# A change to a kernel

A Trainium2 kernel in Tile. Each change is traced through the code before it is run; then its result is given, and at the end why.

## The inputs

From the reference program:

~~~python
kernel_name = 'mk_adj_resnorm_d4_adj_512_889e3e'
~~~

The reference program's inputs, by name, type and shape:

~~~text
x: float32 [128, 128, 512]
adj: float32 [128, 128]
L0_gnn_weight: float32 [512, 512]
L0_gnn_bias: float32 [512]
L1_gnn_Wq: float32 [512, 512]
L1_gnn_Wk: float32 [512, 512]
L1_gnn_Wv: float32 [512, 512]
L2_gnn_W: float32 [512, 512]
L2_gnn_a: float32 [1024, 1]
L2_gnn_beta: float32 [1]
L3_gnn_b: float32 [128]
~~~

## The kernel

This version passes the check below. Parts that the changes do not touch are left out, as marked.

~~~python
from contextlib import ExitStack
import concourse.bass as bass
import concourse.tile as tile
from concourse import mybir
from concourse.masks import make_identity
from concourse._compat import with_exitstack
FP = mybir.dt.float32
AF = mybir.ActivationFunctionType
ALU = mybir.AluOpType
AX = mybir.AxisListType
EPS = 1e-5
ALPHA = 0.2
class InOrder:
    def __init__(self, tc, engine):
        self.tc, self.engine = tc, engine
    def __getattr__(self, name):
        op = getattr(self.engine, name)
        return lambda *args, **kw: self.tc.keep_in_program_order(op(*args, **kw))
@with_exitstack
def kernel_body(
    ctx: ExitStack,
# ... lines 22 to 29 left out
    w2: bass.AP,
# ... lines 31 to 34 left out
):
# ... lines 36 to 38 left out
    B, N, D = x.shape
    P = 128
    assert N == P and D % P == 0
    K = D // P
    Q = P // 32
    H = D // 2
    G = 4
    NG = B // G
    WARM = 8
    assert B % G == 0 and K == 4
# ... lines 49 to 55 stand in the diff
        return psum.tile([P, D], FP, tag="ps", name=name, bufs=2)
    def on_all(row, n):
        return bass.AP(tensor=row.tensor, offset=row.offset, ap=[[0, P], [1, n]])
    adj_sb = const.tile([P, P], FP)
    nc.sync.dma_start(adj_sb, adj)
    x1, x2, x3 = {}, {}, {}
    def load(g):
        x1[g] = data.tile([P, G, D], FP, tag="x1", name=f"x1_{g}", bufs=3)
        if g == 0:
            for b in range(G):
                nc.sync.dma_start(x1[g][:, b, :], x[b])
                if b == 1:
                    nc.sync.dma_start(bias_sb, on_all(bias0, D))
        else:
            sync.dma_start(x1[g], x[g * G : (g + 1) * G].rearrange("b n d -> n b d"))
    bias_sb = const.tile([P, D], FP)
    load(0)
    w0_sb = const.tile([P, K, D], FP)
    nc.scalar.dma_start(w0_sb, w0.rearrange("(k p) f -> p k f", p=P))
    wq_sb = work.tile([P, K, D], FP, tag="tv", name="wq_sb")
    nc.sync.dma_start(wq_sb, wq.rearrange("(k p) f -> p k f", p=P))
    wk_sb = work.tile([P, K, D], FP, tag="c", name="wk_sb")
    nc.sync.dma_start(wk_sb, wk.rearrange("(k p) f -> p k f", p=P))
    wv_sb = work.tile([P, K, D], FP, tag="xB", name="wv_sb")
    nc.sync.dma_start(wv_sb, wv.rearrange("(k p) f -> p k f", p=P))
    w2_sb = const.tile([P, K, D], FP)
    nc.sync.dma_start(w2_sb, w2.rearrange("(k p) f -> p k f", p=P))
    a_sb = data.tile([P, 2, D], FP, tag="x3", name="a_sb", bufs=1)
    nc.sync.dma_start(a_sb.rearrange("p s d -> p (s d)"), on_all(a2, 2 * D))
    beta_sb = const.tile([P, 1], FP)
    nc.sync.dma_start(beta_sb, on_all(beta, 1))
    b3_sb = const.tile([P, 1], FP)
    nc.sync.dma_start(b3_sb, b3.rearrange("(p o) -> p o", o=1))
# ... lines 89 to 95 stand in the diff
    mhalf = const.tile([P, G], FP)
    dve.memset(mhalf, -0.5)
    adjT = const.tile([P, P], FP)
    pt = bank("p_adjT")
    pe.transpose(pt[:, :P], adj_sb, ident)
    dve.tensor_copy(adjT, pt[:, :P])
    warm = bank("p_warm")
    for i in range(WARM):
        pe.matmul(warm[:, :P], ident, ident, start=True, stop=True)
    adj_b = adj_sb[:, None, :].to_broadcast([P, G, P])
    adjT_b = adjT[:, None, :].to_broadcast([P, G, P])
    m_qk = const.tile([P, K, D], FP)
    wvT = const.tile([P, K, D], FP)
    wa = psum.tile([P, 2, D], FP, tag="wa", name="wa")
# ... lines 110 to 125 stand in the diff
            to, left, op, right = (
                (3, blk(1, 1), ALU.subtract, blk(0, 1)),
                (2, t[3], ALU.add, blk(0, 0)),
                (4, blk(1, 0), ALU.subtract, t[2]),
# ... lines 130 to 151 stand in the diff
        for e in range(K):
            pe.transpose(pv[:, e * P : (e + 1) * P], wv_sb[:, e, c * P : (c + 1) * P], ident)
        act.copy(wvT[:, c, :], pv)
    col = const.tile([P, 2, K], FP)
    def prepare_dots(k):
        for i in range(2):
            scr = work.tile([P, D], FP, tag="scr", name=f"scr_wa_{i}_{k}")
            dve.scalar_tensor_tensor(
                scr,
                w2_sb[:, k, :],
# ... lines 162 to 165 left out
                accum_out=col[:, i, k : k + 1],
            )
    def prepare_rows():
        for i in range(2):
            for k in range(K):
                pe.transpose(
                    wa[:, i, k * P : (k + 1) * P],
                    col[:, i, k : k + 1].to_broadcast([P, P]),
                    ident,
                )
    pieces = []
    def emit(at, f, *args):
        pieces.append((at, lambda: f(*args)))
    def each(at, f):
        for b in range(len(at)):
# ... lines 181 to 206 stand in the diff
        stats0=row(14.4, 0.4), norm0=[16.2], m=row(28, 1, 7), scores=row(36.5, 1),
        masked=[39.95], squares=[40.4], turn_rel=[40.3], move_rel=row(41.2, 0.1),
        v=row(42, 1, 7), attend=row(50.6, 1), residual=row(51.0, 1), squares1=row(51.4, 1),
        norm1=[55.5],
    )
    FIRST = {
        0: dict(EARLY, stats0=row(15.8, 0.02), norm0=[15.95], apply0=row(18.0, 0.1), turn=row(20.4, 0.3),
                dots=[57.8, 58.75, 59.9, 60.6], scale=[61.2], spread=[62.0], leaky=[62.3], weighted=[62.9],
                greatest=[64.0], exps=[64.05], divide=[65.05], turn_blocks_2=[65.6], move_2=[65.65]),
        1: dict(y=row(-9.5, 0.3), y_sums=row(-4.0, 0.1), y_w=row(7, 1, 7), stats0=row(14.4, 0.4), norm0=[16.2], attend=[49.7, 52.43, 53.65, 54.02], apply0=row(18.0, 0.1), turn=row(20.3, 0.3),
                x_sums=row(22.5, 0.5)),
    }
    LAST = {
        NG - 3: dict(
            exp=[0.8, 10.5, 13.0, 18.0], elu=[4.4, 12.3, 17.2, 20.9], norm2=[23.3],
            apply2=row(24.6, 0.8), squares3=row(28.0, 0.8), widen=[44.7, 54.9, 55.0, 59.3],
            top=[45.6, 58.77, 58.78, 61.05], norm3=[64.32], apply3=row(66.0, 0.8), store=[69.0],
        ),
        NG - 2: dict(
            scale=[4.2], apply1=row(4.5, 0.9), spread=[6.9], leaky=[7.4], weighted=[9.0],
            greatest=[11.5], exps=[12.2], divide=[14.6], turn_att=[18.35], with_beta=[19.6],
            gather=row(33.1, 0.9), z_sums=row(37.0, 0.05),
            z_w=[37.2, 38.9, 41.0, 42.7, 44.9, 46.6, 48.3], exp=[50.3, 51.0, 53.0, 57.0],
            elu=[51.95, 54.2, 58.8, 64.35], norm2=[66.6], apply2=row(67.9, 0.8),
            widen=[69.3, 70.2, 74.5, 77.3], top=[74.3, 74.9, 76.2, 77.7], stats3=row(75.7, 0.05),
# ... lines 232 to 238 stand in the diff
            norm1=[34.3], dots=row(34.4, 0.1), scale=[42.7], apply1=row(39.0, 0.8),
            spread=[44.0], leaky=[44.1], weighted=[45.6],
            greatest=[47.0], exps=row(48.0, 0.6), divide=row(48.7, 0.6),
            turn_att=row(49.2, 0.6), with_beta=row(49.7, 0.6), gather=[50.0, 50.9, 55.2, 59.6],
            z_w=[51.8, 56.1, 60.4, 63.9], exp=[55.3, 59.6, 63.9, 67.5],
            elu=[56.5, 62.0, 67.5, 70.9], norm2=[58.75, 64.3, 69.8, 73.2],
            apply2=[60.2, 65.8, 71.3, 74.7], widen=[67.45, 68.4, 73.4, 76.0],
            stats3=[61.1, 66.65, 74.1, 76.5], norm3=[62.0, 67.45, 74.2, 76.6],
            top=[69.86, 73.25, 75.5, 77.0],
            apply3=[70.9, 74.3, 76.4, 78.0], store=[71.8, 75.2, 77.3, 78.9],
# ... lines 249 to 251 left out
    LAST_M = 28.0 * (NG - 1) + 28
    def times(g):
        t = {key: [28.0 * g + v for v in at] for key, at in TABLE.items()}
        t.update({key: [28.0 * g + v for v in at] for key, at in FIRST.get(g, {}).items()})
        t.update({key: [LAST_M + v / SLOT for v in at] for key, at in LAST.get(g, {}).items()})
        return t
# ... lines 258 to 264 stand in the diff
            sums = work.tile([P, 3 + keep, 2, 2 * P], FP, tag=tag, name=f"s_{name}")
            s1, s2, s4 = (sums[:, i] for i in range(3))
            s3 = sums[:, 3] if keep else blk(1, 0)
            s["f"] = {1: blk(0, 0), 2: blk(0, 1), 3: s4, 4: blk(1, 1), 5: s1, 6: s2, 7: s3}
            pool.tensor_tensor(s1, blk(1, 0), blk(1, 1), ALU.add)
        emit(at[0], first)
# ... lines 271 to 289 stand in the diff
                pe.matmul(
                    p[:, j, :],
                    a[:, k, j * P : (j + 1) * P],
                    b[:, k, :],
                    start=(first and j == 0 and k == 0),
                    stop=(j == 1 and k == 1),
                    skip_group_check=True,
                )
    def by_columns(p, a, b, first):
        for c in range(2):
            for k in range(2):
                pe.matmul(
                    p[:, c, :],
                    b[:, k, c * P : (c + 1) * P],
                    a[:, k, :],
                    start=(first and c == 0 and k == 0),
                    stop=(c == 1 and k == 1),
# ... lines 307 to 338 stand in the diff
                    stop=True,
                    skip_group_check=True,
# ... lines 341 to 352 stand in the diff
        r = {}
        def fill(where):
# ... lines 355 to 366 stand in the diff
                begin()
            where = REGION[i]
            first = i in (1, 2, 5)
            if first and before is not None and where in before:
                first = False
            elif first:
                r[where] = region(where)
            mul(r[where], s["f"][i], bw[w][i], first)
        def out(i):
            p, dst = r[REGION[i]], c(*BLOCK[i])
            if fresh and i in (1, 6, 5, 4):
# ... lines 378 to 390 stand in the diff
                emit(at[n] - (0.7 if i == 5 else lead), fill, REGION[i])
            emit(at[n], step, i)
            emit(at[n] + 0.72, out, i)
    def rows_of(t):
        return lambda nh, ch: t()[:, 2 * nh : 2 * nh + 2, H * ch : H * ch + H]
    def stats(s, g, b, t):
        if b == 0:
            s["mv"] = small.tile([P, G, 2], FP, tag="mv", name=f"mv_{g}", bufs=6)
        st = small.tile([P, 6], FP, tag="st", name=f"st_{g}_{b}")
        dve.bn_stats(st, t)
        dve.bn_aggr(s["mv"][:, b, :], st)
    def sums_of(s, g):
        for key in ("add", "sq"):
            s[key] = small.tile([P, G], FP, tag=f"ln_{key}", name=f"{key}_{g}")
    def square(s, g, b, x):
        scr = work.tile([P, D], FP, tag="scr3", name=f"scr3_{g}_{b}")
        act.activation(scr, x, AF.Square, accum_out=s["sq"][:, b : b + 1])
    def norm(at, apply_at, s, g, t, from_sums=False):
        n = G // len(at)
        def spread(i):
            sl = slice(i * n, i * n + n)
            ve = small.tile([P, n], FP, tag=f"ve{n}", name=f"ve_{g}_{i}")
            if from_sums:
                m = small.tile([P, G, 1], FP, tag="mean", name=f"mean_{g}")
                s["mv"] = m
                m = m[:, :, 0]
                dve.tensor_scalar(m, s["add"], 1.0 / D, None, op0=ALU.mult)
                dve.tensor_scalar(
                    s["sq"], s["sq"], 1.0 / D, EPS, op0=ALU.mult, op1=ALU.add
                )
                dve.scalar_tensor_tensor(ve, m, -1.0, m, op0=ALU.mult, op1=ALU.mult)
                dve.tensor_tensor(ve, ve, s["sq"], ALU.add)
            else:
                dve.tensor_scalar(ve, s["mv"][:, sl, 1], EPS, None, op0=ALU.add)
            s["r", i] = small.tile([P, n], FP, tag=f"rstd{n}", name=f"rstd_{g}_{i}")
# ... lines 426 to 432 left out
        def apply(b):
            i, j = b // n, b % n
            act.activation(
# ... lines 436 to 439 left out
                scale=s["r", i][:, j : j + 1],
            )
        each(at, spread)
        for i in range(len(at)):
            emit(apply_at[i * n] - 0.1, shift, i)
        each(apply_at, apply)
    def layer0(g, t):
        s = {}
        def aggregate(b):
            if b == 0:
                s["yT"] = work.tile([P, K, G * P], FP, tag="aT_yz", name=f"yT_{g}")
            p = bank(f"p_y_{g}_{b}")
            for k in range(K):
                pe.matmul(
                    p[:, k * P : (k + 1) * P],
                    x1[g][:, b, k * P : (k + 1) * P],
                    adjT,
                    start=True,
                    stop=True,
                )
            act.copy(
                s["yT"][:, :, b * P : (b + 1) * P], p.rearrange("p (k n) -> p k n", k=K)
            )
        inner = g >= 2
# ... lines 464 to 470 stand in the diff
            by_rows,
            s,
            "0",
            rows_of(lambda: x1[g]),
            False,
            before=bias_halves,
            lead=4.4 if g == 0 else 0.7,
            inner=inner,
        )
        each(t["stats0"], lambda b: stats(s, f"0_{g}", b, x1[g][:, b, :]))
        norm(t["norm0"], t["apply0"], s, f"0_{g}", lambda: x1[g])
    def layer1(g, t):
        s = {}
        summed = g < NG - 1
        def turn_blocks(b):
            if b == 0:
                s["xB"] = work.tile([P, Q, K, G, P // Q], FP, tag="xB", name=f"xB_{g}")
                s["xT"] = work.tile([P, K, G * P], FP, tag="aT_x", name=f"xT_{g}")
            dve.transpose(
                s["xB"][:, :, :, b, :].rearrange("p q k u -> p k q u"),
                x1[g][:, b, :].rearrange("p (k q u) -> p k q u", k=K, q=Q),
            )
        def move(a):
            n = P // Q
            for q in range(Q):
                sync.dma_start(
                    s["xT"][q * n : (q + 1) * n].rearrange("p k (b n) -> p (k b) n", b=G)[
# ... lines 498 to 501 left out
        def turn(b):
            if b == 0:
                s["xT"] = work.tile([P, K, G * P], FP, tag="aT_x", name=f"xT_{g}")
            p = bank(f"p_xT_{g}_{b}")
            for k in range(K):
                pe.transpose(
                    p[:, k * P : (k + 1) * P], x1[g][:, b, k * P : (k + 1) * P], ident
                )
            act.copy(
                s["xT"][:, :, b * P : (b + 1) * P], p.rearrange("p (k n) -> p k n", k=K)
            )
        def begin_middle():
            s["tT"] = work.tile([P, K, G * P], FP, tag="tv", name=f"tT_{g}")
        def middle_block(nh, ch):
            return s["tT"][:, 2 * ch : 2 * ch + 2, 2 * P * nh : 2 * P * (nh + 1)]
        def scores(b):
            if b == 0:
                s["p"] = bank(f"p_rel_{g}")
            for k in range(K):
                pe.matmul(
                    s["p"][:, b * P : (b + 1) * P],
                    s["tT"][:, k, b * P : (b + 1) * P],
                    s["xT"][:, k, b * P : (b + 1) * P],
                    start=(k == 0),
# ... lines 526 to 544 stand in the diff
                    s["relB"][:, b // 2].rearrange("p q (u j) -> p q u j", j=2)[:, :, :, b % 2],
                    s["rel"][:, b, :].rearrange("p (q u) -> p q u", q=Q),
                )
        def turn_last():
            p = bank(f"p_relT_{g}")
            for b in range(G):
                pe.transpose(p[:, b * P : (b + 1) * P], s["rel"][:, b, :], ident)
            s["relT"] = work.tile([P, 2, 2 * P], FP, tag="relT", name=f"relT_{g}")
            act.copy(
# ... lines 554 to 556 left out
        def move_rel(a):
            n = P // Q
            for q in range(Q):
                sync.dma_start(
                    s["relT"][q * n : (q + 1) * n, :, 2 * a * n : 2 * (a + 1) * n],
                    s["relB"][a * n : (a + 1) * n, :, q, :],
                )
        def inverse():
            s["rn"] = small.tile([P, G], FP, tag="rn", name=f"rn_{g}")
            pool.tensor_tensor(s["rn"], s["n2"], mhalf, ALU.pow)
        def begin_values():
            s["v"] = work.tile([P, G, D], FP, tag="tv", name=f"v_{g}")
        def attend(b):
# ... lines 570 to 577 left out
        def residual(b):
            if b == 0:
                x2[g] = data.tile([P, G, D], FP, tag="x2", name=f"x2_{g}")
                if summed:
                    sums_of(s, f"1_{g}")
            dve.scalar_tensor_tensor(
# ... lines 584 to 588 left out
                op1=ALU.add,
                **(dict(accum_out=s["add"][:, b : b + 1]) if summed else {}),
            )
        def dots(b):
            if b == 0:
                s["d"] = small.tile([P, 2, G], FP, tag="d12", name=f"d12_{g}")
            for i in range(2):
                scr = work.tile([P, D], FP, tag="scr", name=f"scr_{g}_{b}_{i}")
                dve.scalar_tensor_tensor(
                    scr,
                    x2[g][:, b, :],
# ... lines 600 to 603 left out
                    accum_out=s["d"][:, i, b : b + 1],
                )
        def scale_dots():
            for i in range(2):
                dve.scalar_tensor_tensor(
# ... lines 609 to 613 left out
                    op1=ALU.add,
                )
            dve.tensor_tensor(
                s["d"], s["d"], s["r", 0][:, None, :].to_broadcast([P, 2, G]), ALU.mult
            )
            s12[g] = s["d"]
        if g < 2:
            each(t["turn"], turn)
        else:
# ... lines 623 to 629 stand in the diff
        each(t["scores"], scores)
        emit(t["masked"][0], masked)
        emit(t["squares"][0], squares)
        if g < NG - 1:
            emit(t["turn_rel"][0], turn_rel)
            each(t["move_rel"], move_rel)
        else:
            emit(t["turn_rel"][0], turn_last)
        emit(t["inverse"][0], inverse)
        product(
            t["v"], f"v_{g}", by_rows, s, "v", rows_of(lambda: s["v"]), True, begin_values,
            inner=inner,
        )
        each(t["attend"], attend)
        each(t["residual"], residual)
        if g == NG - 1:
            each(t["stats1"], lambda b: stats(s, f"1_{g}", b, x2[g][:, b, :]))
        each(t["dots"], dots)
        emit(t["scale"][0], scale_dots)
        if summed:
            each(t["squares1"], lambda b: square(s, f"1_{g}", b, x2[g][:, b, :]))
        norm(t["norm1"], t["apply1"], s, f"1_{g}", lambda: x2[g], summed)
    s12 = {}
    def layer2(g, t):
        s = {}
        late = g >= NG - 2
        summed = g < NG - 3
        def spread():
            if late or g == 0:
                p = bank(f"p_s2_{g}")
                for b in range(G):
                    pe.transpose(
                        p[:, b * P : (b + 1) * P],
                        s12[g][:, 1, b : b + 1].to_broadcast([P, P]),
                        ident,
                    )
                s["s2"] = p.rearrange("p (b n) -> p b n", b=G)
# ... lines 667 to 680 stand in the diff
                s12[g][:, 0, :, None].to_broadcast([P, G, P]),
                ALU.add,
            )
            dve.scalar_tensor_tensor(e, e, ALPHA, e, op0=ALU.mult, op1=ALU.max)
            s["e"] = e
        def weighted():
            pool.tensor_tensor(s["e"], s["e"], adj_b, ALU.mult)
        def greatest():
            s["nm"] = small.tile([P, G], FP, tag="nm", name=f"nm_{g}")
            dve.tensor_reduce(s["nm"], s["e"], AX.X, ALU.max, negate=True)
        def exps(i):
            if i == 0:
                s["sums"] = small.tile([P, G], FP, tag="sums", name=f"sums_{g}")
            for b in range(i * n, i * n + n):
                act.activation(
# ... lines 696 to 699 left out
                    accum_out=s["sums"][:, b : b + 1],
                )
        def divide(i):
            rs = small.tile([P, n], FP, tag=f"rs{n}", name=f"rs_{g}_{i}")
            dve.reciprocal(rs, s["sums"][:, i * n : i * n + n])
            if not late:
                for b in range(G):
                    e = s["e"][:, b, :]
                    dve.scalar_tensor_tensor(
                        e, e, rs[:, b : b + 1], beta_i, op0=ALU.mult, op1=ALU.add
                    )
                return
            e = s["e"][:, i * n : i * n + n, :]
# ... lines 713 to 721 stand in the diff
            if i == 0:
                s["eT"] = work.tile([P, G, P], FP, tag="eT", name=f"eT_{g}")
            dve.tensor_tensor(
                s["eT"][:, i * n : i * n + n, :],
                s["p", i].rearrange("p (b n) -> p b n", b=G)[:, i * n : i * n + n, :],
                beta_b[:, i * n : i * n + n, :],
# ... lines 728 to 734 stand in the diff
            )
        def move():
            m = P // Q
            blocks = dram.tile([P, Q, G * m], FP, tag="eB", name=f"eBd_{g}")
            sync.dma_start(blocks, s["eB"].rearrange("p q b u -> p q (b u)"))
            eT = work.tile([P, Q, G, m], FP, tag="eT", name=f"eT_{g}")
            for q in range(Q):
                sync.dma_start(
                    eT[q * m : (q + 1) * m].rearrange("p a b u -> p a (b u)"),
                    blocks.rearrange("(a j) q n -> q j a n", a=Q)[q],
                )
            s["eT"] = eT.rearrange("p a b u -> p b a u")
        def gather(b):
            if b == 0:
                s["zT"] = work.tile([P, K, G * P], FP, tag="aT_yz", name=f"zT_{g}")
            p = bank(f"p_z_{g}_{b}")
            for k in range(K):
                pe.matmul(
                    p[:, k * P : (k + 1) * P],
                    x2[g][:, b, k * P : (k + 1) * P],
# ... lines 755 to 757 left out
                )
            act.copy(
                s["zT"][:, :, b * P : (b + 1) * P], p.rearrange("p (k n) -> p k n", k=K)
            )
        def begin():
# ... lines 763 to 780 stand in the diff
                if g < NG - 2:
                    x3[g] = data.tile([P, G, D], FP, tag="x3", name=f"x3_{g}", bufs=1)
                elif g < NG - 1:
                    x3[g] = work.tile([P, G, D], FP, tag="tv", name=f"x3_{g}")
                else:
                    x3[g] = work.tile([P, G, D], FP, tag="xB", name=f"x3_{g}")
            x = x3[g][:, b, :]
            dve.scalar_tensor_tensor(
                x, s["c", b], 0.0, x2[g][:, b, :], op0=ALU.max, op1=ALU.add
            )
            if summed:
                if b == 0:
                    sums_of(s, f"2_{g}")
                dve.scalar_tensor_tensor(
                    x, s["m", b], 1.0, x, op0=ALU.min, op1=ALU.add,
                    accum_out=s["add"][:, b : b + 1],
                )
            else:
                dve.scalar_tensor_tensor(x, s["m", b], 1.0, x, op0=ALU.min, op1=ALU.add)
                stats(s, f"2_{g}", b, x)
        n = G // len(t["exps"])
        emit(t["spread"][0], spread)
        emit(t["leaky"][0], leaky)
        emit(t["weighted"][0], weighted)
        emit(t["greatest"][0], greatest)
        each(t["exps"], exps)
        each(t["divide"], divide)
        if late:
            each(t["turn_att"], turn_att)
            each(t["with_beta"], with_beta)
        else:
            emit(t["turn_blocks_2"][0], turn_blocks)
# ... lines 813 to 824 stand in the diff
        if summed:
            each([v + 0.7 for v in t["elu"]], lambda b: square(s, f"2_{g}", b, x3[g][:, b, :]))
        norm(t["norm2"], t["apply2"], s, f"2_{g}", lambda: x3[g], summed)
    def layer3(g, t):
        s = {}
        def widen(b):
            other = {
                (NG - 3, 1): "pi", (NG - 3, 2): "r12", (NG - 2, 0): "pi", (NG - 2, 1): "r12",
                (NG - 1, 3): "pi", (NG - 2, 3): "r12",
            }.get((g, b))
# ... lines 835 to 841 stand in the diff
                for key in ("sq", "sum", "top", "r"):
                    s[key] = small.tile([P, G], FP, tag=f"l3_{key}", name=f"{key}_{g}", bufs=2)
            scr = work.tile([P, D], FP, tag="scr3", name=f"scr3_{g}_{b}")
            act.activation(scr, x3[g][:, b, :], AF.Square, accum_out=s["sq"][:, b : b + 1])
        def top(b):
            x = x3[g][:, b, :]
            mx = small.tile([P, 1], FP, tag="mx", name=f"mx_{g}_{b}")
            dve.tensor_reduce(mx, s["a", b], AX.X, ALU.max)
            tp = s["top"][:, b : b + 1]
            act.activation(tp, mx, AF.Relu, bias=b3_sb)
            act.activation(x, x, AF.Identity, bias=tp, accum_out=s["sum"][:, b : b + 1])
        def spread(i):
            sl = slice(i * n, i * n + n)
            s["mean", i] = small.tile([P, n], FP, tag=f"l3_mean{n}", name=f"mean3_{g}_{i}")
            dve.tensor_scalar(s["mean", i], s["sum"][:, sl], -1.0 / D, None, op0=ALU.mult)
            d = small.tile([P, n], FP, tag=f"l3_d{n}", name=f"d3_{g}_{i}")
            dve.tensor_tensor(d, s["mean", i], s["top"][:, sl], ALU.add)
            dve.scalar_tensor_tensor(d, d, -1.0, d, op0=ALU.mult, op1=ALU.mult)
            dve.tensor_scalar(s["sq"][:, sl], s["sq"][:, sl], 1.0 / D, EPS, op0=ALU.mult, op1=ALU.add)
            dve.tensor_tensor(d, d, s["sq"][:, sl], ALU.add)
# ... lines 862 to 865 left out
        def apply(b):
            x = x3[g][:, b, :]
            act.activation(
# ... lines 869 to 872 left out
                scale=s["r"][:, b : b + 1],
            )
        def store(i):
# ... lines 876 to 883 left out
        def top_late(b):
            if b == 0:
                s["top"] = small.tile([P, G], FP, tag="l3_top", name=f"top_{g}", bufs=2)
# ... lines 887 to 890 left out
        def shift_late(i):
# ... lines 892 to 894 left out
            dve.tensor_tensor(m, s["mv"][:, sl, 0], s["top"][:, sl], ALU.add)
            dve.tensor_tensor(m, s["top"][:, sl], m, ALU.subtract)
            dve.tensor_tensor(m, m, s["r", i], ALU.mult)
        def apply_late(b):
            x = x3[g][:, b, :]
            act.activation(
# ... lines 901 to 904 left out
                scale=s["r", b // n][:, b % n : b % n + 1],
            )
        n = G // len(t["store"])
        each(t["widen"], widen)
        if g < NG - 2:
            squared = t.get("squares3", [v - 0.1 for v in t["widen"]])
            each(squared, squares)
            each(t["top"], top)
            each(t["norm3"], spread)
            for i in range(len(t["norm3"])):
                emit(t["apply3"][i * n] - 0.1, shift, i)
            each(t["apply3"], apply)
        else:
            each(t["stats3"], lambda b: stats(s, f"3_{g}", b, x3[g][:, b, :]))
            each(t["norm3"], spread_early)
            each(t["top"], top_late)
            for i in range(len(t["norm3"])):
                emit(t["top"][i * n + n - 1] + 0.01, shift_late, i)
            each(t["apply3"], apply_late)
        each(t["store"], store)
    emit(
        6.0,
        lambda: dve.tensor_tensor(
# ... lines 928 to 946 stand in the diff
    for _, f in sorted(pieces, key=lambda p: p[0]):
        f()
_INS = ['x', 'adj', 'L0_gnn_weight', 'L0_gnn_bias', 'L1_gnn_Wq', 'L1_gnn_Wk', 'L1_gnn_Wv',
        'L2_gnn_W', 'L2_gnn_a', 'L2_gnn_beta', 'L3_gnn_b']
_OUTS = [((128, 128, 512), 'float32')]
def kernel(**inputs):
# ... lines 953 to 958 left out
    arrays, args = {}, []
    for name in _INS:
        a = _np.ascontiguousarray(inputs[name])
        arrays[f"in_{name}_dram"] = a
        args.append(nc.dram_tensor(f"in_{name}_dram", a.shape, _mybir.dt.from_np(a.dtype), kind="ExternalInput").ap())
    for i, (shape, dtype) in enumerate(_OUTS):
        dt = _mybir.dt.from_np(_np.dtype(dtype))
        args.append(nc.dram_tensor(f"out_{i}_dram", shape, dt, kind="ExternalOutput").ap())
    with _tile.TileContext(nc) as tc:
        kernel_body(tc, *args)
# ... lines 969 to 971 left out
~~~

## The check

Each version is built for the chip and then run in the instruction-level simulator with its race detector on. The run must end, and the outputs must be finite and agree with the reference within bounds. A version can fail by a data race, a semaphore race, a deadlock, NaN or inf, wrong values, a read of memory that it has not written, or a refusal by the build. The simulator fills memory that was never written with NaN and refuses most reads of bytes that still belong to an earlier tile. Tile gives a tile its slot at its first write; tiles of one tag take their slots in the order in which the code first writes them, while other ready work may be reordered; a deadlock over slots is found when the kernel is built. The race detector takes semaphore waits and drains, with what follows from them, as order. Queue order serves between TensorE's matmuls and transposes, except in the row-tile case below; on another engine it does not order a compute instruction's write after an earlier compute instruction's read, whatever the distance. It also counts as data races, when nothing orders them, two engines on one PSUM bank and 32-partition quadrant, reads included; two matmuls from different row tiles of one tiling mode into one bank and quadrant; and two Pool instructions in which different Q7 cores both read or both write the same 16 partitions, the cores being counted from each operand's start partition. A wait on an engine's compute instruction covers its earlier compute instructions. Most reads of SBUF or PSUM bytes last written under another tensor's name are refused, padding included.

## Change 1, to the kernel above

~~~diff
--- before.py
+++ after.py
@@ -49,7 +49,7 @@
     const = ctx.enter_context(tc.tile_pool(name="const", bufs=1))
     data = ctx.enter_context(tc.tile_pool(name="data", bufs=2))
     work = ctx.enter_context(tc.tile_pool(name="work", bufs=1))
-    small = ctx.enter_context(tc.tile_pool(name="small", bufs=4))
+    small = ctx.enter_context(tc.tile_pool(name="small", bufs=3))
     psum = ctx.enter_context(tc.tile_pool(name="psum", bufs=1, space=bass.MemoryType.PSUM))
     dram = ctx.enter_context(tc.tile_pool(name="dram", bufs=2, space=bass.MemoryType.DRAM))
     def bank(name):
@@ -89,7 +89,7 @@
     bias_halves = {0: bias_sb[:, :H], 2: bias_sb[:, H:]}
     ident = const.tile([P, P], FP)
     make_identity(nc, ident)
-    for tag, n in (("r0", 2), ("r12", 1)):
+    for tag, n in (("r0", 1), ("r12", 1)):
         for i in range(n):
             r = psum.tile([P, 2, H], FP, tag=tag, name=f"first_{tag}_{i}", bufs=n)
             pe.matmul(r, ident, ident[:, None, :].to_broadcast([P, G, P]), start=True, stop=True)
@@ -110,16 +110,15 @@
     wa_sum = const.tile([P, 2], FP)
     beta_i = const.tile([P, P], FP)
     beta_b = beta_i[:, None, :].to_broadcast([P, G, P])
-    def weight_blocks(at, key, w, keep=0, tag=None):
+    def weight_blocks(at, key, w, tag=None, inner_at=None):
         def blk(kh, ch):
             return w[:, 2 * kh : 2 * kh + 2, H * ch : H * ch + H]
         t = {}
         def factor(i):
             if i == 0:
                 home, args = (const, {}) if tag is None else (data, dict(tag=tag))
-                u = home.tile([P, 3 + keep, 2, H], FP, name=f"t_{key}", **args)
-                t.update({2: u[:, 0], 3: u[:, 1], 4: u[:, 2]})
-                t[1] = u[:, 3] if keep else blk(0, 1)
+                u = home.tile([P, 3, 2, H], FP, name=f"t_{key}", **args)
+                t.update({1: blk(0, 1), 2: u[:, 0], 3: u[:, 1], 4: u[:, 2]})
                 bw[key] = {
                     1: blk(0, 0), 2: blk(1, 0), 3: blk(1, 1), 4: t[4], 5: t[1], 6: t[2], 7: t[3],
                 }
@@ -130,22 +129,23 @@
                 (1, blk(0, 1), ALU.subtract, blk(0, 0)),
             )[i]
             dve.tensor_tensor(t[to], left, right, op)
-        def inner():
-            b = blk(1, 0)
+        def inner(i):
+            b = bw[key][i]
             quad = {(k, c): b[:, k, c * P : (c + 1) * P] for k in range(2) for c in range(2)}
-            v = const.tile([P, 4, P], FP, name=f"u_{key}")
+            v = const.tile([P, 4, P], FP, name=f"u{i}_{key}")
             u = {2: v[:, 0], 3: v[:, 1], 4: v[:, 2], 1: v[:, 3]}
             dve.tensor_tensor(u[3], quad[1, 1], quad[0, 1], ALU.subtract)
             dve.tensor_tensor(u[2], u[3], quad[0, 0], ALU.add)
             dve.tensor_tensor(u[4], quad[1, 0], u[2], ALU.subtract)
             dve.tensor_tensor(u[1], quad[0, 1], quad[0, 0], ALU.subtract)
-            bw_inner[key] = {
+            bw_inner[key, i] = {
                 1: quad[0, 0], 2: quad[1, 0], 3: quad[1, 1], 4: u[4], 5: u[1], 6: u[2], 7: u[3],
             }
         for i in range(4):
             emit(at[i], factor, i)
-        if tag is None:
-            emit(at[3], inner)
+        for n, i in enumerate((2, 4)):
+            if inner_at is not None:
+                emit(inner_at[n], inner, i)
     bw, bw_inner = {}, {}
     def prepare_v(c):
         pv = bank(f"p_wv{c}")
@@ -181,26 +181,26 @@
             emit(at[b], f, b)
     def row(at, step, n=G):
         return [at + i * step for i in range(n)]
-    YS = 1.3
     TABLE = dict(
-        load=[-20], y=[0.74, 1.12, 3.36, 3.74], y_sums=[4.5, 5.0, 5.5, 8.0], y_w=row(6.66, 1, 7),
+        load=[-20], y=[0.749, 2.176, 3.506, 5.127], y_sums=[5.75, 6.3, 8.4, 9.3],
+        y_inner=[6.85, 7.73, 8.06, 8.95], y_w=row(6.651, 1, 7),
         stats0=[13.7, 14.05, 14.4, 14.7], norm0=[15.15], apply0=row(15.9, 0.33),
         turn=row(21.4, 1), turn_blocks=row(17.3, 0.5),
-        move=row(19.3, 0.1), x_sums=row(25.3, 0.5), m=row(28, 1, 7),
-        scores=[35.4, 35.78, 38.02, 38.4],
-        masked=[38.85], squares=[39.2], turn_rel=[39.1],
-        move_rel=row(39.8, 0.1), inverse=[41.0], v=row(41.3, 1, 7),
-        attend=[51.12, 52.43, 53.65, 54.02],
-        residual=[51.45, 52.8, 54.0, 54.4], squares1=[51.85, 53.2, 54.35, 54.8],
-        dots=[51.75, 53.1, 54.6, 55.6], norm1=[55.9], scale=[57.2],
+        move=row(19.3, 0.1), x_sums=row(25.3, 0.5), x_inner=row(27.3, 0.3), m=row(28, 1, 7),
+        scores=[35.4, 36.827, 38.157, 39.778],
+        masked=[40.2], squares=[40.6], turn_rel=[40.5],
+        move_rel=row(41.2, 0.1), inverse=[42.5], v=row(41.302, 1, 7),
+        attend=[51.22, 52.54, 54.14, 54.51],
+        residual=[51.6, 52.92, 54.5, 54.9], squares1=[52.0, 53.3, 54.9, 55.3],
+        dots=[51.9, 53.3, 54.95, 55.6], norm1=[56.1], scale=[57.2],
         apply1=row(65.4, 0.33),
-        spread=[57.3], leaky=[61.3], weighted=[62.6], greatest=[63.2], exps=[63.25],
+        spread=[57.3], leaky=[61.3], weighted=[63.2], greatest=[63.7], exps=[63.75],
         divide=[64.6], turn_att=[68.6], with_beta=[69.0], turn_blocks_2=[64.95], move_2=[65.0],
-        gather=[70.04, 70.42, 72.66, 73.04],
-        z_sums=row(73.9, 0.5), z_w=row(76.69, 1, 7), exp=[84.1, 84.9, 96.0, 99.2],
+        gather=[70.051, 71.478, 72.808, 74.429],
+        z_sums=row(75.0, 0.5), z_inner=[76.1, 76.4, 77.2, 77.5], z_w=row(76.69, 1, 7), exp=[84.1, 84.9, 96.0, 99.2],
         elu=[85.9, 86.7, 96.85, 99.9], norm2=[101.3], apply2=row(102.3, 0.33),
-        widen=[103.95, 104.32, 105.43, 105.81], top=[104.4, 104.95, 105.85, 106.3],
-        norm3=[107.3], apply3=row(108.45, 0.33), store=[109.9],
+        widen=[103.95, 104.32, 105.44, 106.85], top=[104.4, 104.95, 105.85, 107.25],
+        norm3=[108.1], apply3=row(108.6, 0.33), store=[110.0],
     )
     EARLY = dict(
         y=row(0.5, 1), y_sums=row(4.3, 0.5), y_w=row(7, 1, 7),
@@ -232,7 +232,7 @@
             norm3=[75.95], apply3=row(79.0, 0.8), store=[82.0],
         ),
         NG - 1: dict(
-            m=[0.0, 1.73, 3.46, 5.2, 7.4, 9.1, 10.8], scores=row(12.7, 0.9), masked=[16.4],
+            load_w2=[-20.0], m=[0.0, 1.73, 3.46, 5.2, 7.4, 9.1, 10.8], scores=row(12.7, 0.9), masked=[16.4],
             squares=[17.2], turn_rel=[20.3], inverse=[19.0],
             v=[16.7, 18.4, 20.6, 22.3, 24.0, 25.8, 27.5],
             attend=row(29.4, 0.86), residual=row(30.4, 0.87), stats1=row(33.9, 0.1),
@@ -258,7 +258,7 @@
     ORDER = (1, 2, 6, 5, 7, 3, 4)
     REGION = {1: 0, 6: 0, 7: 0, 4: 0, 2: 1, 5: 2, 3: 2}
     BLOCK = {1: (0, 0), 2: (0, 0), 6: (0, 1), 3: (0, 1), 5: (1, 1), 7: (1, 1), 4: (1, 0)}
-    def left_factors(at, s, aT, tag, name, keep, inner=0):
+    def left_factors(at, s, aT, tag, name, keep, inner_at=None):
         def blk(nh, kh):
             return s[aT][:, 2 * kh : 2 * kh + 2, 2 * P * nh : 2 * P * (nh + 1)]
         def first():
@@ -271,19 +271,30 @@
         emit(at[1], lambda: pool.tensor_tensor(s["f"][6], s["f"][5], blk(0, 0), ALU.subtract))
         emit(at[2], lambda: pool.tensor_tensor(s["f"][7], blk(0, 0), blk(1, 0), ALU.subtract))
         emit(at[3], lambda: pool.tensor_tensor(s["f"][3], blk(0, 1), s["f"][6], ALU.subtract))
-        def inner_sums():
+        def inner_sums(i):
             a = {
-                (j, k): s[aT][:, 2 + k, j * P : (j + 1) * P] for j in range(2) for k in range(2)
+                (j, k): s[aT].rearrange("p k (h j n) -> p k h j n", h=2, j=2)[:, 2 + k, :, j, :]
+                for j in range(2)
+                for k in range(2)
             }
-            v = work.tile([P, 4, P], FP, tag=tag + "i", name=f"si_{name}")
-            s1, s2, s3, s4 = (v[:, i] for i in range(4))
-            pool.tensor_tensor(s1, a[1, 0], a[1, 1], ALU.add)
-            pool.tensor_tensor(s2, s1, a[0, 0], ALU.subtract)
-            pool.tensor_tensor(s3, a[0, 0], a[1, 0], ALU.subtract)
-            pool.tensor_tensor(s4, a[0, 1], s2, ALU.subtract)
-            s["fi"] = {1: a[0, 0], 2: a[0, 1], 3: s4, 4: a[1, 1], 5: s1, 6: s2, 7: s3}
-        if inner:
-            emit(at[2] + inner, inner_sums)
+            if i == 0:
+                v = work.tile([P, 3, 2, P], FP, tag=tag + "i", name=f"si_{name}")
+                s["s1"], s["s2"], s["s4"] = (v[:, n] for n in range(3))
+                for nh, product in ((0, 2), (1, 4)):
+                    s["f", product] = {
+                        1: a[0, 0][:, nh], 2: a[0, 1][:, nh], 3: s["s4"][:, nh],
+                        4: a[1, 1][:, nh], 5: s["s1"][:, nh], 6: s["s2"][:, nh],
+                        7: a[1, 0][:, nh],
+                    }
+            to, left, op, right = (
+                (s["s1"], a[1, 0], ALU.add, a[1, 1]),
+                (s["s2"], s["s1"], ALU.subtract, a[0, 0]),
+                (s["s4"], a[0, 1], ALU.subtract, s["s2"]),
+                (a[1, 0], a[0, 0], ALU.subtract, a[1, 0]),
+            )[i]
+            pool.tensor_tensor(to, left, right, op)
+        if inner_at is not None:
+            each(inner_at, inner_sums)
     def by_rows(p, a, b, first):
         for j in range(2):
             for k in range(2):
@@ -307,32 +318,32 @@
                     skip_group_check=True,
                 )
     SMALL = (
-        ((1, 2), (((0, 0), 1), ((0, 0), 0))),
-        ((6, 5), (((1, 1), 2), ((0, 1), 0))),
-        ((7,), (((1, 1), 0),)),
-        ((4, 3), (((0, 1), 2), ((1, 0), 0))),
+        ((1, 2, 5), (((1, 1), 2), ((0, 0), 1), ((0, 0), 0))),
+        ((6, 3), (((0, 1), 2), ((0, 1), 0))),
+        ((7, 4), (((1, 0), 3), ((1, None), 0))),
     )
+    SMALL_BANK = {1: 0, 6: 0, 7: 0, 2: 1, 5: 2, 3: 2, 4: 3}
     STEPS = {
         key: (
-            {1: (0.0, 0.45), 6: (1.69, 2.4), 5: (2.62, 3.3), 7: (4.22, 4.9), 3: (5.16, 5.85), 4: (5.91, 6.6)},
-            ((1.5, 1.65), (2.43, 2.6), (4.12, 4.18), (4.97, 5.15)),
+            {1: (0.0, 0.45 + 0.3 * (key == "0")), 6: (1.427, 2.1), 7: (2.757, 3.45), 5: (4.378, 5.1), 3: (5.708, 6.4)},
+            {2: ((1.136, 1.43), (2.563, 2.76), (4.184, 4.38)), 4: ((3.893, 4.2), (5.514, 5.71), (6.457, 6.65))},
         )
         for key in ("m", "0", "v")
     }
     STEPS["2"] = (
-        {1: (0.0, 0.6), 6: (1.69, 2.4), 5: (3.0, 3.7), 7: (4.21, 4.9), 3: (5.9, 6.55), 4: (6.64, 7.3)},
-        ((1.5, 1.7), (2.81, 2.97), (4.11, 4.2), (5.71, 5.88)),
+        {1: (0.0, 0.6), 6: (1.41, 2.1), 7: (3.1, 3.8), 5: (4.7, 5.4), 3: (6.39, 7.1)},
+        {2: ((1.12, 1.42), (2.9, 3.1), (4.51, 4.72)), 4: ((4.22, 4.55), (6.19, 6.4), (7.13, 7.33))},
     )
-    def inner_product(at, name, mul, s, w, c):
+    def inner_product(at, which, name, mul, s, w, c):
         columns = mul is by_columns
         q = {}
         def step(n):
             if n == 0:
-                q["p"] = psum.tile([P, Q, P], FP, tag="pi", name=f"pi_{name}", bufs=1)
+                q["p"] = psum.tile([P, Q, P], FP, tag="pi", name=f"pi{which}_{name}", bufs=2)
             for i in SMALL[n][0]:
-                a, b = s["fi"][i], bw_inner[w][i]
+                a, b = s["f", which][i], bw_inner[w, which][i]
                 pe.matmul(
-                    q["p"][:, {2: 1, 5: 2, 3: 2}.get(i, 0), :],
+                    q["p"][:, SMALL_BANK[i], :],
                     b if columns else a,
                     a if columns else b,
                     start=(i == 1),
@@ -341,12 +352,16 @@
                 )
         def out(n):
             for (j, h), i in SMALL[n][1]:
-                dst = c(0, 0)
-                x, y = (h, j) if columns else (j, h)
-                dst = dst[:, x, y * P : (y + 1) * P]
-                dve.tensor_tensor(dst, q["p"][:, i, :], dst, ALU.add)
-        for n in range(len(SMALL)):
-            begins, read = STEPS[w][1][n]
+                dst, src = c(*BLOCK[which]), q["p"][:, i, :]
+                if h is None:
+                    dst = dst.rearrange("p a (b n) -> p a b n", b=2)
+                    dst = dst[:, :, j, :] if columns else dst[:, j]
+                    src = src[:, None, :].to_broadcast([P, 2, P])
+                else:
+                    x, y = (h, j) if columns else (j, h)
+                    dst = dst[:, x, y * P : (y + 1) * P]
+                dve.tensor_tensor(dst, src, dst, ALU.add)
+        for n, (begins, read) in enumerate(STEPS[w][1][which]):
             emit(at + begins, step, n)
             emit(at + read, out, n)
     def product(at, name, mul, s, w, c, fresh, begin=None, before=None, lead=0.7, inner=False):
@@ -355,12 +370,9 @@
             r[where] = region(where)
             act.copy(r[where], before[where][:, None, :].to_broadcast([P, 2, H]))
         def region(where):
+            tag = ("r0", "pi", "r12")[where]
             return psum.tile(
-                [P, 2, H],
-                FP,
-                tag="r0" if where == 0 else "r12",
-                name=f"r{where}_{name}",
-                bufs=2 if where == 0 else 1,
+                [P, 2, H], FP, tag=tag, name=f"r{where}_{name}", bufs=2 if tag == "pi" else 1
             )
         def step(i):
             if i == 1 and begin is not None:
@@ -378,13 +390,24 @@
                 act.copy(dst, p)
             else:
                 dve.tensor_tensor(dst, p, dst, ALU.add)
+        def out_inner(i):
+            p = r[REGION[i]]
+            for block in (1, 1), (1, 0):
+                dst = c(*(block if i == 7 else BLOCK[i]))
+                if fresh and REGION[i] == 0:
+                    act.copy(dst, p)
+                else:
+                    dve.tensor_tensor(dst, p, dst, ALU.add)
+                if i != 7:
+                    break
         if inner:
-            inner_product(at[0], name, mul, s, w, c)
-            for i, (begins, ends) in STEPS[w][0].items():
+            for which in (2, 4):
+                inner_product(at[0], which, name, mul, s, w, c)
+            for i, (begins, read) in STEPS[w][0].items():
                 if before is not None and i in (1, 5):
                     emit(at[0] + (0.2 if i == 5 else -lead), fill, REGION[i])
                 emit(at[0] + begins, step, i)
-                emit(at[0] + ends, out, i)
+                emit(at[0] + read, out_inner, i)
             return
         for n, i in enumerate(ORDER):
             if before is not None and i in (1, 5):
@@ -464,7 +487,7 @@
         if g > 0:
             emit(t["load"][0], load, g)
         each(t["y"], aggregate)
-        left_factors(t["y_sums"], s, "yT", "s_yz", f"y_{g}", 0, YS * inner)
+        left_factors(t["y_sums"], s, "yT", "s_yz", f"y_{g}", 0, t["y_inner"] if inner else None)
         product(
             t["y_w"],
             f"y_{g}",
@@ -526,19 +549,19 @@
                     stop=(k == K - 1),
                 )
         def masked():
-            s["rel"] = work.tile([P, G, P], FP, tag="rel", name=f"rel_{g}", bufs=2)
+            s["rel"] = work.tile([P, G, P], FP, tag="e", name=f"rel_{g}", bufs=2)
             dve.tensor_tensor(
                 s["rel"], s["p"].rearrange("p (b n) -> p b n", b=G), adjT_b, ALU.mult
             )
         def squares():
             s["n2"] = small.tile([P, G], FP, tag="n2", name=f"n2_{g}")
             for b in range(G):
-                scr = work.tile([P, P], FP, tag="sq", name=f"sq_{g}_{b}", bufs=2)
+                scr = work.tile([P, P], FP, tag="sq", name=f"sq_{g}_{b}")
                 act.activation(
                     scr, s["rel"][:, b, :], AF.Square, accum_out=s["n2"][:, b : b + 1]
                 )
         def turn_rel():
-            s["relB"] = work.tile([P, 2, Q, 2 * P // Q], FP, tag="relB", name=f"relB_{g}")
+            s["relB"] = work.tile([P, 2, Q, 2 * P // Q], FP, tag="blocks", name=f"relB_{g}", bufs=2)
             s["relT"] = work.tile([P, 2, 2 * P], FP, tag="relT", name=f"relT_{g}")
             for b in range(G):
                 dve.transpose(
@@ -623,7 +646,7 @@
             each(t["turn_blocks"], turn_blocks)
             each(t["move"], move)
         inner = 1 <= g < NG - 1
-        left_factors(t["x_sums"], s, "xT", "s_x", f"x_{g}", 1, 0.51 * inner)
+        left_factors(t["x_sums"], s, "xT", "s_x", f"x_{g}", 1, t["x_inner"] if inner else None)
         product(
             t["m"], f"m_{g}", by_columns, s, "m", middle_block, True, begin_middle, inner=inner
         )
@@ -667,14 +690,14 @@
             else:
                 line = dram.tile([P, G], FP, tag="s2", name=f"s2d_{g}")
                 sync.dma_start(line, s12[g][:, 1, :])
-                wide = work.tile([P, P, G], FP, tag="s2", name=f"s2_{g}")
+                wide = work.tile([P, P, G], FP, tag="blocks", name=f"s2_{g}", bufs=2)
                 sync.dma_start(
                     wide.rearrange("p n b -> p (n b)"),
                     line.rearrange("n b -> (n b)")[None, :].to_broadcast([P, P * G]),
                 )
                 s["s2"] = wide.rearrange("p n b -> p b n")
         def leaky():
-            e = work.tile([P, G, P], FP, tag="e", name=f"e_{g}")
+            e = work.tile([P, G, P], FP, tag="e", name=f"e_{g}", bufs=2)
             dve.tensor_tensor(
                 e,
                 s["s2"],
@@ -713,9 +736,7 @@
             engine = pool if n == G else dve
             engine.tensor_tensor(e, e, rs[:, :, None].to_broadcast([P, n, P]), ALU.mult)
         def turn_att(i):
-            s["p", i] = psum.tile(
-                [P, D], FP, tag=("pi", "r12")[i % 2], name=f"p_eT_{g}_{i}", bufs=1
-            )
+            s["p", i] = psum.tile([P, D], FP, tag="pi", name=f"p_eT_{g}_{i}", bufs=2)
             for b in range(i * n, i * n + n):
                 pe.transpose(s["p", i][:, b * P : (b + 1) * P], s["e"][:, b, :], ident)
         def with_beta(i):
@@ -728,7 +749,7 @@
                 ALU.add,
             )
         def turn_blocks():
-            s["eB"] = work.tile([P, Q, G, P // Q], FP, tag="eB", name=f"eB_{g}")
+            s["eB"] = work.tile([P, Q, G, P // Q], FP, tag="blocks", name=f"eB_{g}", bufs=2)
             dve.transpose(
                 s["eB"].rearrange("p q b u -> p b q u"),
                 s["e"].rearrange("p b (q u) -> p b q u", q=Q),
@@ -763,18 +784,22 @@
             s["c"] = work.tile([P, G, D], FP, tag="c", name=f"c_{g}")
             for b in range(G):
                 s["c", b] = s["c"][:, b, :]
+        def load_again():
+            s["w2"] = data.tile([P, K, D], FP, tag="x1", name="w2_again", bufs=3)
+            sync.dma_start(s["w2"], w2.rearrange("(k p) f -> p k f", p=P))
         def direct(b):
-            s["c", b] = psum.tile([P, D], FP, tag="r0", name=f"c_{g}_{b}", bufs=2)
+            tag = ("r0", "pi")[b % 2]
+            s["c", b] = psum.tile([P, D], FP, tag=tag, name=f"c_{g}_{b}", bufs=1 + b % 2)
             for k in range(K):
                 pe.matmul(
                     s["c", b],
                     s["zT"][:, k, b * P : (b + 1) * P],
-                    w2_sb[:, k, :],
+                    s["w2"][:, k, :],
                     start=(k == 0),
                     stop=(k == K - 1),
                 )
         def exp(b):
-            s["m", b] = work.tile([P, D], FP, tag="m", name=f"m_{g}_{b}", bufs=3)
+            s["m", b] = work.tile([P, D], FP, tag="m", name=f"m_{g}_{b}", bufs=2)
             act.activation(s["m", b], s["c", b], AF.Exp)
         def elu(b):
             if b == 0:
@@ -813,12 +838,13 @@
             emit(t["move_2"][0], move)
         each(t["gather"], gather)
         if g < NG - 1:
-            left_factors(t["z_sums"], s, "zT", "s_yz", f"z_{g}", 0, 0.51 * (not late))
+            left_factors(t["z_sums"], s, "zT", "s_yz", f"z_{g}", 0, None if late else t["z_inner"])
             product(
                 t["z_w"], f"z_{g}", by_rows, s, "2", rows_of(lambda: s["c"]), True, begin,
                 inner=not late,
             )
         else:
+            emit(t["load_w2"][0], load_again)
             each(t["z_w"], direct)
         each(t["exp"], exp)
         each(t["elu"], elu)
@@ -835,7 +861,9 @@
             if other is None:
                 s["a", b] = bank(f"p_a_{g}_{b}")
             else:
-                s["a", b] = psum.tile([P, D], FP, tag=other, name=f"p_a_{g}_{b}", bufs=1)
+                s["a", b] = psum.tile(
+                    [P, D], FP, tag=other, name=f"p_a_{g}_{b}", bufs=2 if other == "pi" else 1
+                )
             pe.matmul(s["a", b], adjT, x3[g][:, b, :], start=True, stop=True)
         def squares(b):
             if b == 0:
@@ -928,19 +956,19 @@
             bias_halves[2], bias_halves[2], bias_halves[0], ALU.subtract
         ),
     )
-    weight_blocks(row(-1, 0), "0", w0_sb)
-    weight_blocks([11.85, 11.86, 12.85, 12.86], "k", wk_sb, 1, "x2")
+    weight_blocks(row(-1, 0), "0", w0_sb, inner_at=[30.0, 30.2])
+    weight_blocks([11.85, 11.86, 12.85, 12.86], "k", wk_sb, tag="x2")
     qk = {"qT": wq_sb}
     left_factors(row(12.0, 0.1), qk, "qT", "s_x", "q", 1)
     product(row(14, 1, 7), "qk", by_rows, qk, "k", rows_of(lambda: m_qk), True)
-    weight_blocks([19.8, 19.81, 20.9, 20.91], "m", m_qk)
+    weight_blocks([19.8, 19.81, 20.9, 20.91], "m", m_qk, inner_at=[31.0, 32.0])
     each(row(21.0, 0.1), prepare_v)
     each([29.8, 30.4, 34.0, 34.5], prepare_dots)
     emit(34.9, lambda: dve.tensor_scalar(beta_i, ident, beta_sb, None, op0=ALU.mult))
-    weight_blocks(row(36.0, 1.0), "v", wvT)
+    weight_blocks(row(36.0, 1.0), "v", wvT, inner_at=[39.6, 40.0])
     emit(49.0, prepare_rows)
     emit(57.76, lambda: dve.tensor_reduce(wa_sum, wa, AX.X, ALU.add, negate=True))
-    weight_blocks(row(72.3, 0.1), "2", w2_sb, 1)
+    weight_blocks(row(72.3, 0.1), "2", w2_sb, inner_at=[73.0, 73.1])
     for g in range(NG):
         for layer in (layer0, layer1, layer2, layer3):
             layer(g, times(g))
~~~

### Trace

1. The hunks, in order.
- `small` goes from 4 slots to 3.
- Warm-up: `r0` gets one tile instead of two.
- `weight_blocks`: `keep` is gone and `t[1]` is always `blk(0, 1)`; inner factors are built for blocks 2 and 4, at `inner_at`.
- Tables: new times, with `y_inner`, `x_inner`, `z_inner` and `load_w2`.
- `left_factors`: `inner_sums` becomes four steps on Pool, the last written in place into `aT`.
- `SMALL`, `SMALL_BANK`, `STEPS`, `inner_product`: two inner products per product, `pi` with 2 slots.
- `region`: tags `r0`, `pi`, `r12`. `out_inner` is new.
- Tags: `rel` joins `e` (2 slots); `relB`, `s2`, `eB` share `blocks` (2 slots); `sq` has 1, `m` 2.
- `turn_att` and `direct` move to `pi`/`r0`. `w2_again` reloads W2 into tag `x1`.

2. PSUM banks. `ps` 2, `wa` [P, 2, 512] fp32 = 4 KiB = 2, `r0` 1, `r12` 1, `pi` 2. The sum is 8, which is all of them.

3. Does `fill` still find the written bits set? It copies bias into regions 0 and 2, tags `r0` and `r12`, and the warm-up matmul writes all 512 columns of each. The Trainium skill's PSUM page says VectorE and ScalarE writes leave the bits alone and that a matmul without `first_mm` adds where the bit is set. Later users of those banks, such as `by_rows`, write all 512 columns, so the bits end set. Closed for both banks.

4. Inner algebra. `SMALL` step 0 runs products 1, 2, 5 into columns 0, 1, 2; only product 1 has `start`, so the others find clear bits and overwrite. Reads: P5 to (1,1), P2 and P1 to (0,0). Step 1 adds P6 to column 0 and P3 to column 2; both go to (0,1). Step 2 adds P7 to column 0 and writes P4 to column 3: P4 goes to (1,0), column 0 to (1,0) and (1,1). This matches the outer scheme of `REGION` and `BLOCK`.

5. Shapes in `out`. For `h is None`, `dst` [P, 2, 256] becomes [P, 2, 2, 128]; by rows `dst[:, 1]` is [P, 2, 128], by columns `dst[:, :, 1, :]` is [P, 2, 128]. The broadcast `src` is [P, 2, 128]. Legal, with one PSUM input.

6. `out_inner` order with `fresh`. Copies land at 0.45 (0,0), 2.1 (0,1) and 3.45 (both (1,1) and (1,0)). Inner adds come at 1.43 (0,0), 2.76 (0,1), 4.38 for block (0,0)'s remaining rows, and from 4.2 on (1,0). Each add follows its block's first copy.

7. `pi` slots. Inner product 2 is live from 0 to 4.38, inner product 4 from 3.893 to 6.65. Two at once fit in two slots. The z product's second lives to 20.69 + 7.33 = 28.02 in the 28-unit period, and the next m takes its first at 28.0; still two.

8. `w2_sb`. With `t[1]` now `blk(0, 1)`, `factor(3)` overwrites part of `w2_sb` at 72.6. Who reads W2 afterwards? `prepare_dots` ran at 34.5 at the latest. `direct` reads `s["w2"]`, reloaded by `load_again` at LAST_M − 20/`SLOT`, ahead of `z_w` at 51.8. Closed by the reload.

9. `m` with 2 slots at the end. NG−2: exp 50.3, 51.0, elu 51.95, exp 53.0, elu 54.2. NG−1: exp 55.3, elu 56.5. Then NG−2 exp 57.0; NG−1 exp 59.6 after elu 58.8; 63.9 after elu 62.0; 67.5 after 64.35. Never a third live tile.

10. The in-place inner step. `a[j, k]` is `s[aT][:, 2 + k, :, j, :]` with columns split as (h, j, n). The fourth step is `(a[1, 0], a[0, 0], ALU.subtract, a[1, 0])`. It destroys plane 2 of `aT` in columns 128–255 (h=0) and 384–511 (h=1). The question is who reads these columns later expecting the original.

11. Case y, groups 2 and up (`inner = g >= 2`). Times: `y_sums=[5.75, 6.3, 8.4, 9.3]`, `y_inner=[6.85, 7.73, 8.06, 8.95]`. Pieces are sorted by time, so the order is first (5.75), s2 (6.3), inner 0, 1, 2, s3 (8.4), inner 3 (8.95), then at 9.3:
`pool.tensor_tensor(s["f"][3], blk(0, 1), s["f"][6], ALU.subtract)`.
`blk(0, 1)` is `yT[:, 2:4, 0:256]`, which contains plane 2, columns 128–255, overwritten 0.35 earlier. So s4 is formed from a00 − a10 in one quarter of its block. Outer product 3 uses it and is added into block (0,1) of `x1`. Tile orders the accesses as the program has them, so no race is reported; the value is simply wrong.

12. Case x. `x_sums` ends at 26.8 and `x_inner=row(27.3, 0.3)` does its in-place step at 28.2, so the outer s4 is sound. But `scores` at 35.4 and later reads `s["xT"][:, k, b * P : (b + 1) * P]` for all k. For b = 1 and b = 3, plane k = 2 now holds the difference instead of x transposed. The outer sums pass `keep=1` here, so that s3 does not overwrite `xT`; the inner step ignores `keep`. This touches `1 <= g < NG - 1`, beginning with group 1. No printed line restores `xT`.

13. Case z. `z_sums` ends at 76.5 and the in-place step is at 77.5, after s4; outer blocks 2 and 4 are only used through the inner product. Sound.

14. Does the damage wash out? In x, a quarter of the 512-long contraction of two batch elements' scores is replaced by other finite data of similar size. `rel` is multiplied with v, then normalised and added to the residual. In y, product 3 shifts a 256 × 256 block of the layer 0 output. Neither is a rounding-size change.

15. Remaining places. `blocks`: each tile is 512 fp32, 2 KiB, the same shape class. `e`: `rel` is read by `turn_rel` at 40.5 and `e` lives from 61.3 to about 65, so two slots serve. SBUF cannot be totalled, because several tiles' lines are left out. `small` at 3 slots: `d12` is written at 51.9 and read at 61.3, well inside one period. No deadlock appears in the printed lines.

16. Forecast. Two faults are certain on every schedule: `xT` is overwritten before `scores` reads it, met first in group 1, and `yT` is overwritten before s4 is formed, from group 2. Both give finite, ordered and initialised data, so neither detector speaks and NaN is not expected. The build looks acceptable. The run should end with outputs that disagree with the reference.

Verdict before the run: it gives wrong values (chance of passing: 4 in 100).

### Result

The version deadlocked.

~~~text
DeadlockException: Deadlock detected!
Tile r0_y_1_435 (needed by I-436, InstTensorCopy from kernel.py::18) is waiting for a slot of tag 'r0' of pool 'psum' (bufs=1); all of that tag's slots are held by r0_m_0_366.
If the tiles on a line above must be live at the same time, raise bufs= for their tag or give some of them another tag.
  line 995, in kernel: with _tile.TileContext(nc) as tc:
~~~

## Trying a fix

`I-436` is the ACT copy in `fill`, waiting for `r0`'s one slot, held by `r0_m_0`. Group 1 has `y_w` at 35, so `fill` is emitted at 35 - 0.7 = 34.3. Group 0's last `m` product starts at 34, and its `out` is an `act.copy` at 34.72, behind `fill` on ordered ACT. `bufs=1` set this off. The fill must fall between 34.72 and 35; only this lead is too long. Steps 11 and 12 hold too: y's in-place step must follow 9.3. x needs its own factor until `v` ends near 47.76; a `blocks` slot serves, since `relB`, `s2` and `eB` take only one at a time. `move` at 47.3 likewise precedes `v`'s last `xT` read at 47.759, so it shifts to 47.8.

~~~diff
--- before.py
+++ after.py
@@ -184,8 +184,8 @@
     TABLE = dict(
         load=[-20], y=[0.749, 2.176, 3.506, 5.127], y_sums=[5.75, 6.3, 8.4, 9.3],
-        y_inner=[6.85, 7.73, 8.06, 8.95], y_w=row(6.651, 1, 7),
+        y_inner=[6.85, 7.73, 8.06, 9.35], y_w=row(6.651, 1, 7),
         stats0=[13.7, 14.05, 14.4, 14.7], norm0=[15.15], apply0=row(15.9, 0.33),
         turn=row(21.4, 1), turn_blocks=row(17.3, 0.5),
-        move=row(19.3, 0.1), x_sums=row(25.3, 0.5), x_inner=row(27.3, 0.3), m=row(28, 1, 7),
+        move=row(19.8, 0.1), x_sums=row(25.3, 0.5), x_inner=row(27.3, 0.3), m=row(28, 1, 7),
         scores=[35.4, 36.827, 38.157, 39.778],
         masked=[40.2], squares=[40.6], turn_rel=[40.5],
@@ -281,9 +281,12 @@
                 v = work.tile([P, 3, 2, P], FP, tag=tag + "i", name=f"si_{name}")
                 s["s1"], s["s2"], s["s4"] = (v[:, n] for n in range(3))
+                s["s3"] = a[1, 0]
+                if keep:
+                    s["s3"] = work.tile([P, 2, P], FP, tag="blocks", name=f"s3i_{name}", bufs=2)
                 for nh, product in ((0, 2), (1, 4)):
                     s["f", product] = {
                         1: a[0, 0][:, nh], 2: a[0, 1][:, nh], 3: s["s4"][:, nh],
                         4: a[1, 1][:, nh], 5: s["s1"][:, nh], 6: s["s2"][:, nh],
-                        7: a[1, 0][:, nh],
+                        7: s["s3"][:, nh],
                     }
             to, left, op, right = (
@@ -291,5 +294,5 @@
                 (s["s2"], s["s1"], ALU.subtract, a[0, 0]),
                 (s["s4"], a[0, 1], ALU.subtract, s["s2"]),
-                (a[1, 0], a[0, 0], ALU.subtract, a[1, 0]),
+                (s["s3"], a[0, 0], ALU.subtract, a[1, 0]),
             )[i]
             pool.tensor_tensor(to, left, right, op)
@@ -498,5 +501,5 @@
             False,
             before=bias_halves,
-            lead=4.4 if g == 0 else 0.7,
+            lead={0: 4.4, 1: 0.2}.get(g, 0.7),
             inner=inner,
         )
~~~

The bias fill at 34.8 now follows the copy at 34.72 that frees `r0`. The y sum reads `yT` before the in-place step, and `xT` stays whole for `scores`. `blocks` then holds the inner factor and at most one of `relB`, `s2` or `eB`, so two slots suffice and SBUF does not grow. The left-out lines, the unseen `SLOT` scale of the last groups and another hidden slot cycle remain the risks. Chance of passing: 77 in 100.

The patched version passed the check.

The pass confirms that emitting `fill` at 34.8 removes the cycle; the patched version was not run on a chip. It cures the fault and keeps the single `r0` slot. It gives up x's in-place step. Moving `move` to 19.8 was no like case: its DMAs wait in the sync queue for a PE read that does not wait for them. No run tested that hunk or the factor edits alone.

## Why change 1 failed

One slot per live tile of a tag is the rule that decides the case, and the message states it; the times come from the code. The wait alone would not deadlock. The copy that frees the slot goes through the same `act`, which `InOrder` keeps in program order, so it cannot pass `fill`; the binding of `act` itself is left out. Before the change, `bufs=2 if where == 0` gave `fill` another slot.

On a chip. The build stops while the instructions are being ordered, so no program exists and nothing reaches a chip.

The trace in hindsight. Step 3 treated `fill` only for written bits; step 7 ran live ranges for `pi` alone, although `r0` had gone from two slots to one. Step 15's "No deadlock appears in the printed lines" therefore rested on no check of `r0`.

Step 7 also starts inner product 2 at 0; it begins at 1.136, so the next `m` takes `pi` at 29.136, not 28.0. Its count of two survives.

Step 6 places the inner add at 2.76 in (0,1). It goes to sub-block (0,1) of outer block (0,0), because `out` writes into `c(*BLOCK[which])` and `BLOCK[2]` is (0,0). The copy at 0.45 still comes first, so the step's conclusion stands.

Step 14 makes y's damage too wide. The spoiled quarter of s4 lies in columns 128–255, and `by_rows` uses them only for j = 1. So product 3 would be wrong in 128 rows by 256 columns, half of its block.

Steps 11 and 12 follow from the code. The patched version has neither fault: y's in-place step comes at 9.35, after s4 is formed at 9.3, and x writes its factor into a tile of its own. Their wrong values were never run. Step 16 erred in ranking them first and finding the build acceptable.

To carry over. When a tag's slot count is cut to one, compare each tile's first write, early fills included, with the last read of the tag's previous tile in emission time, especially for the first groups with their own time tables. With one slot, a first write emitted before that read deadlocks only if the read must in turn wait for it, as it does here behind `fill` on one ordered engine; otherwise the write only waits, as `move` does.
